# A change to a kernel

A Trainium2 kernel in raw Bass. Each change is traced through the code before it is run; then its result is given, and at the end why.

## The inputs

From the reference program:

~~~python
kernel_name = 'mk_flamingo_gated_d2_seqx_r8_3b70f5'
~~~

The reference program's inputs, by name, type and shape:

~~~text
x: float32 [32, 128, 128]
ctx_1024: float32 [32, 128, 128]
g_xattn: float32 [2]
g_ffn: float32 [2]
L0_xattn_ifgate_w: float32 [16, 384]
L0_xattn_ifgate_b: float32 [16]
L0_xattn_outnorm_w: float32 [128]
L0_ffn_W1: float32 [512, 128]
L0_ffn_b1: float32 [512]
L0_ffn_W2: float32 [128, 512]
L0_ffn_b2: float32 [128]
L1_ffn_gate_weight: float32 [8, 128]
L1_ffn_w1: float32 [8, 512, 128]
L1_ffn_b1: float32 [8, 512]
L1_ffn_w2: float32 [8, 128, 512]
L1_ffn_b2: float32 [8, 128]
~~~

## The kernel

This version passes the check below. Parts that the changes do not touch are left out, as marked.

~~~python
import math
from contextlib import ExitStack
import concourse.bass as bass
import concourse.mybir as mybir
F32 = mybir.dt.float32
BF16 = mybir.dt.bfloat16
I16 = mybir.dt.int16
I32 = mybir.dt.int32
U32 = mybir.dt.uint32
ALU = mybir.AluOpType
ACT = mybir.ActivationFunctionType
AX = mybir.AxisListType.X
P = 128
B = 32
D = 128
NH, DH = 8, 16
HID = 512
NC = HID // P
E = 8
G4 = B // 4
# ... lines 21 to 24 left out
LN_EPS, NORM_EPS, BACKEND_EPS = 1e-5, 1e-6, 5e-5
# ... lines 26 to 39 left out
LN_R = math.log(RADIX)
UP_W, DIAG_W, MEET_W = 1.079, 0.5395, 1.5
SLACK = 0.41
# ... lines 43 to 53 stand in the diff
            return stack.enter_context(nc.sbuf_tensor(name, shape, dt))
        def sem(name):
            return stack.enter_context(nc.semaphore(name))
        xs = sb("xs", [P, B, D])
        cs = sb("cs", [P, B, D])
        xn_w1 = sb("xn_w1", [P, B * D])
        kT_w2 = sb("kT_w2", [P, B * D])
        A = sb("A", [P, 16384])
# ... lines 62 to 64 left out
        PS = stack.enter_context(nc.psum_tensor("PS", [P, 8, 512], F32))
# ... lines 66 to 107 left out
        path = Bm[:, 0:4096].rearrange("p (b j) -> p b j", b=B)
        x4 = A[:, 0:4096].rearrange("p (b d) -> p b d", b=B)
        x4h = A[:, 4096:6144].bitcast(BF16)
        x4l = A[:, 6144:8192].bitcast(BF16)
        x4f = Bm[:, 8192:12288].rearrange("p (g t) -> p g t", g=G4)
# ... lines 113 to 115 left out
        w1h = xn_w1[:, 0:2048].bitcast(BF16).rearrange("p (e c t) -> p e c t", e=E, c=NC)
# ... lines 117 to 119 left out
        identf = sb("identf", [P, P])
# ... lines 121 to 123 left out
        iota2 = sb("iota2", [P, P])
# ... lines 125 to 132 left out
        pm = sb("pm", [P, 16])
        hneg = sb("hneg", [P, 8])
        hpos = sb("hpos", [P, 8])
        cst = sb("cst", [P, 8])
        bns = sb("bns", [P, B, 6])
        lnt = sb("lnt", [P, 8, B])
# ... lines 139 to 148 left out
        small_t = sb("small_t", [P, 92])
# ... lines 150 to 169 left out
        pathm = Bm[:, 4096:8192].rearrange("p (b j) -> p b j", b=B)
        hmm = sb("hmm", [P, 2, B])
        selw = A[:, 16000:16384].bitcast(BF16).rearrange("p (k n) -> p k n", k=3)
        eT = sb("eT", [P, 2, B])
        ec = sb("ec", [P, B])
# ... lines 175 to 186 left out
        cand, digit, base = seli[:, 4:7], seli[:, 8:11], seli[:, 12:15]
        ykept = Bm[:, 0:NS * 4096]
# ... lines 189 to 195 stand in the diff
            "out_cleared", "ld_ready", "sc_ready", "exp_done", "prod_done", "av_done", "ot_kept", "o_turned", "o_kept",
            "gain_ready", "norm_step", "onto_step", "osq_done", "osum_done", "root_step", "roots_ready", "weighted", "x2_ready",
            "mm_ready", "mm_turned", "mm_global", "mm_spread", "scale_ready", "x_scaled", "xq_ready",
            "xq_turned", "xqT_kept", "aw_in", "w_scaled", "wq_ready", "wq_turned", "wq_kept",
# ... lines 200 to 208 stand in the diff
        ctx_in = [sem(f"ctx_in{c}") for c in range(4)]
        raw_in = [sem(f"raw_in{c}") for c in range(4)]
        rows_in = x_in + ctx_in[:1]
        def bank(n, a=0, b=512):
            return PS[:, n, a:b]
        def bankb(n):
            return PS[:, n, 0:256].bitcast(BF16)
# ... lines 216 to 221 stand in the diff
            return (av_res if left else av)[:, :, 0:4]
        def flat(v, w):
# ... lines 224 to 230 left out
        def rep(ap, n):
            return ap.unsqueeze(1).to_broadcast([ap.shape[0], n, ap.shape[1]])
# ... lines 233 to 238 left out
        def spread_out(f):
            return f.rearrange("p (n j) -> p n j", j=4).unsqueeze(3).to_broadcast([P, 8, 4, DH])
        def last(ap, n):
            return ap.unsqueeze(2).to_broadcast([ap.shape[0], ap.shape[1], n])
# ... lines 243 to 254 left out
        def _(sp):
# ... lines 256 to 260 left out
            for c in range(4):
                sp.dma_start(xs[:, 8 * c:8 * c + 8], x[8 * c:8 * c + 8].rearrange("b t d -> t b d")).then_inc(x_in[c], 16)
                sp.dma_start(cs[:, 8 * c:8 * c + 8], ctx_[8 * c:8 * c + 8].rearrange("b t d -> t b d")).then_inc(ctx_in[c], 16)
                if c == 0:
                    for dst, src in small:
                        sp.dma_start(dst, src).then_inc(S["small_in"], 16)
            sp.wait_ge(S["consts_made"], 1)
            for copy in range(3):
                for k in range(4):
                    r = 32 * copy + 8 * k
                    sp.dma_start(b2blk[r:r + 8, k, :], m_b2).then_inc(S["b2_in"], 16)
# ... lines 272 to 288 left out
            for k, blk in enumerate([*range(NS, 3 * NS), *range(NS)]):
                sp.wait_ge(S["bias_added"], k + 1)
# ... lines 291 to 296 left out
        def _(pool):
            steps = [0]
            def link(ins):
                steps[0] += 1
                ins.then_inc(S["pool_step"], 1)
                pool.wait_ge(S["pool_step"], steps[0])
# ... lines 303 to 316 left out
            pool.affine_select(out=neg[:], in_=neg[:], compare_op=ALU.is_ge, fill=-BIG, base=0, pattern=line, channel_multiplier=-1).then_inc(S["consts_made"], 1)
            pool.wait_ge(S["consts_made"], 1)
            pool.tensor_copy(negs[0:64], neg[64:128]).then_inc(S["mask_swapped"], 1)
            pool.wait_ge(S["mask_swapped"], 1)
            pool.tensor_copy(negs[64:128], neg[0:64]).then_inc(S["mask_swapped"], 1)
            pool.wait_ge(S["mask_swapped"], 2)
            pool.wait_ge(S["consts_made"], 1)
# ... lines 324 to 357 left out
            link(pool.tensor_copy(less, identf[:]))
# ... lines 359 to 375 left out
            pool.memset(rr[:, 0:1], BIG)
            pool.memset(rt[0:HALF, 0, 0:1], 0.0).then_inc(S["rt_ready"], 1)
# ... lines 378 to 416 stand in the diff
                    for c in range(NC):
                        low(blk, e, c)
            b2f = b2blk[:].rearrange("p k d -> p (k d)")
            pool.wait_ge(S["b2_in"], 16 * 12)
            link(pool.tensor_copy(b2parts, b2f))
            pool.tensor_tensor(b2parts[64:96], b2f[64:96], b2parts[64:96], ALU.subtract).then_inc(S["b2_split"], 1)
        @block.scalar
        def _(act):
            steps = [0]
            def link(ins):
                steps[0] += 1
                ins.then_inc(S["act_step"], 1)
                act.wait_ge(S["act_step"], steps[0])
            def ln(n, halves=(0, 1)):
                for h in halves:
                    act.wait_ge(S["bn_done"], 2 * n + h + 1)
                    if n == 1 and h == 0:
                        w = slice(16 * h, 16 * h + 16)
                        link(act.activation(lnt[:, 5, w], lnt[:, 4, w], ACT.Ln, bias=cst[:, 0:1]))
                        act.activation(lnt[:, 7, w], lnt[:, 5, w], ACT.Exp, scale=-0.5).then_inc(S["ln_sqrt"], 1)
                        continue
                    act.activation(lnt[:, 5, 16 * h:16 * h + 16], lnt[:, 4, 16 * h:16 * h + 16], ACT.Sqrt, bias=cst[:, 0:1]).then_inc(S["ln_sqrt"], 1)
            act.sem_inc(S["h_gelu"], 4)
            act.preload_act_table_set("sqrt_and_others")
            def keep_ctx(g):
                act.wait_ge(S["c_turned"], g + 1)
                act.activation(kT[:, 512 * g:512 * g + 512], bank(2 + g % 2), ACT.Copy).then_inc(S["k_kept"], 1)
# ... lines 444 to 448 left out
            def keep_sums(n):
                act.wait_ge(S["gates_summed"], n + 1)
                act.activation(sums[:, n], bank(4 + n), ACT.Copy).then_inc(S["gates_kept"], 1)
# ... lines 452 to 466 left out
            act.wait_ge(S["small_in"], 16 * 9)
            act.activation(tg[:], tgr[:], ACT.Tanh).then_inc(S["tg_ready"], 1)
# ... lines 469 to 474 left out
            act.activation(nlf, nlf, ACT.Ln, bias=cst[:, 3:4]).then_inc(S["nlf_ready"], 1)
# ... lines 476 to 479 left out
            def cut(r, w, j):
# ... lines 481 to 486 left out
                act.activation(flat(side(av_cut, j), w), flat(rows_of(j, r == 1), w), ACT.Copy).then_inc(S["cut_done"], 1)
            def last_part(j):
                act.wait_ge(S["left_over"], 4 * j + 3)
                act.activation(flat(side(av_part, j), 0), flat(rows_of(j, True), 0), ACT.Identity, scale=pm[:, 4:5]).then_inc(S["part_ready"], 1)
# ... lines 491 to 498 left out
            act.activation(wtmp[:, HID:2 * HID], w2n, ACT.Identity, scale=qs[:, 3:4], bias=cst[:, 2:3]).then_inc(S["w_scaled"], 1)
# ... lines 500 to 504 left out
            def keep_turned(b):
# ... lines 506 to 508 left out
                act.activation(ot[:, b % 2].rearrange("p m t -> p (m t)"), bank(6, 0, 2 * P), ACT.Copy).then_inc(S["ot_kept"], 1)
            def keep(b):
# ... lines 511 to 514 left out
                act.activation(oall[:, b % 16, :].rearrange("p (j w) -> p j w", j=NH), own, ACT.Copy).then_inc(S["o_kept"], 1)
# ... lines 516 to 520 left out
            def roots(m):
                act.wait_ge(S["osum_done"], m + 1)
                f = lambda k: fin[:, k, 32 * m:32 * m + 32]
                if m == G4 - 1:
                    act.activation(f(0), f(1), ACT.Sqrt).then_inc(S["roots_ready"], 1)
# ... lines 526 to 529 left out
            for b in range(B):
                weights_exp(b, 0)
                weights_exp(b, 1)
                if b == 5:
                    act.wait_ge(S["power_ready"], 1)
                    act.activation(pwf[:], iota2[:], ACT.Exp, scale=0.5 * LN_R, bias=cst[:, 4:5]).then_inc(S["powers_made"], 1)
                    act.activation(pwh[:], iota2[:, 0:QC], ACT.Exp, scale=0.5 * LN_R, bias=pm[:, 10:11]).then_inc(S["powers_made"], 1)
# ... lines 537 to 563 left out
            for n in range(2):
                act.wait_ge(S["wq_turned"], n + 1)
                dst = w1q if n == 0 else w2q.rearrange("p c d -> p (c d)")
                act.activation(dst, bankb(5 + n), ACT.Copy).then_inc(S["wq_kept"], 1)
            act.activation(gwarm, cst[:, 0:1], ACT.Gelu)
            def scale_x(c):
# ... lines 570 to 572 left out
                act.activation(xqi[:, w], xn_w1[:, w], ACT.Copy, scale=qs[:, 8:9]).then_inc(S["x_scaled"], 1)
# ... lines 574 to 576 left out
            def keep_xqT(nb):
                act.wait_ge(S["xq_turned"], nb + 1)
                act.activation(xqT[:, 512 * nb:512 * nb + 512], bankb(nb % 2), ACT.Copy).then_inc(S["xqT_kept"], 1)
            def move_keys(nb):
# ... lines 581 to 584 left out
                act.activation(own[:, :, 1, ::-1], less_first[:, :, 1], ACT.Identity, bias=identf[:, 0:1]).then_inc(S["k_moved"], 1)
            keep_xqT(0)
            for nb in range(G4):
                if nb + 1 < G4:
                    keep_xqT(nb + 1)
                for c in range(NC):
                    act.wait_ge(S["ffn1_done"], NC * nb + c + 1)
                    act.activation(hid[:, c, 512 * nb:512 * nb + 512], bank(2 + c), ACT.Gelu, scale=qs[:, 12:13],
                                   bias=small_t[:, 80 + c:81 + c]).then_inc(S["gelu_done"], 1)
# ... lines 594 to 600 left out
            act.activation(aa[:], bank(6, 0, B), ACT.Copy).then_inc(S["csq_done"], 1)
            act.preload_act_table_set("sqrt_and_others")
            act.wait_ge(S["scale_ready"], 3)
            for nb in range(G4):
                part = (slice(2 if nb < 2 else 0, NC), slice(512 * nb, 512 * nb + 512))
                act.activation(hqi[:, *part], hid[:, *part], ACT.Copy, scale=qs[:, 16:17]).then_inc(S["h_scaled"], 1)
            ln(2, (0,))
            def keep_x3(g):
# ... lines 609 to 611 left out
                act.activation(xT2[:, g % 2, :], bank(g % 2), ACT.Copy, scale=-2.0).then_inc(S["x3T_kept"], 1)
            def root_distances(g):
                act.wait_ge(S["dsq_ready"], g + 1)
                own = slice(4 * g, 4 * g + 4)
                act.activation(rooted[0:HALF, own], dsq[0:HALF, own], ACT.Sqrt).then_inc(S["rooted_done"], 1)
                act.activation(rooted[HALF:P, own, ::-1], dsq[HALF:P, own], ACT.Sqrt).then_inc(S["rooted_done"], 1)
# ... lines 618 to 625 left out
            def pass_edges(e):
                s0, s1 = EACH * e, min(EACH * e + EACH, NSTEP - LAG)
                act.wait_ge(S["row_done"], s1)
                act.activation(rt[HALF:P, s0 + LAG + 1:s1 + LAG + 1, 0], rt[0:HALF, s0 + 1:s1 + 1, QC], ACT.Copy).then_inc(S["edge_kept"], 1)
            def move_codes(m):
                s0 = LAG + MOVE * m
                act.wait_ge(S["code_step"], 2 * (s0 + MOVE))
                act.activation(kb[0:HALF, MOVE * m:MOVE * m + MOVE, QC:P], kb[HALF:P, s0:s0 + MOVE, 0:QC], ACT.Copy).then_inc(S["w_moved"], 1)
# ... lines 634 to 639 left out
            act.activation(zt[:, 0:HALF], PS[0:HALF, 0, 0:HALF], ACT.Copy).then_inc(S["meet_kept"], 1)
            move_codes(MOVES - 2)
            act.wait_ge(S["meet_turned"], 2)
            act.activation(zt[:, HALF:P], PS[0:HALF, 1, 0:HALF], ACT.Copy).then_inc(S["meet_kept"], 1)
            move_codes(MOVES - 1)
            act.wait_ge(S["crossed"], 1)
            act.activation(ee[B:2 * B, HALF:HALF + 1], crossing[:, 3:4], ACT.Copy, scale=MEET_W).then_inc(S["enter_ready"], 1)
            def high(n):
                act.wait_ge(S["raw_turned"], n + 1)
                act.activation(weights(n)[0][:, n % E], four(bank(4 + n % 4)), ACT.Copy).then_inc(S["raw_kept"], 1)
            def rest(n):
                act.wait_ge(S["w_left"], n + 1)
                act.activation(weights(n)[1][:, n % E], four(bank(4 + n % 4)), ACT.Copy).then_inc(S["w_split"], 1)
            for n in range(2 * E + 1):
                if n < 2 * E:
# ... lines 655 to 675 stand in the diff
                    act.wait_ge(S["h_ready"], blk * (E * NC) + (e * NC + c + 1))
                    b1 = small_t[:, 48 + e * NC + c:49 + e * NC + c]
                    act.activation(hf[:, e % 2, c, :], bank(c), ACT.Gelu_apprx_tanh, bias=b1).then_inc(S["h_gelu"], 1)
# ... lines 679 to 700 stand in the diff
                for e in range(1, E):
                    gelu(blk, e)
                    keep_y(blk, e - 1)
                gelu(blk + 1, 0)
                keep_y(blk, E - 1)
            for e in range(1, E):
                gelu(NS, e)
                if e == 1:
                    act.wait_ge(S["gt_turned"], 1)
                    act.activation(gpT, bias_bank_b[0:96], ACT.Copy).then_inc(S["gt_kept"], 1)
                elif e <= 5:
                    for g in (2 * e - 4, 2 * e - 3):
                        act.wait_ge(S["gb_done"], g + 1)
                        act.activation(gbias[:, 512 * g:512 * g + 512], bank(6 + g % 2), ACT.Copy).then_inc(S["gb_kept"], 1)
            with act.Fori(NS + 1, G4) as blk:
                for e in range(E):
                    gelu(blk, e)
        @block.vector
        def _(dve):
            steps = [0]
            def link(ins):
                steps[0] += 1
                ins.then_inc(S["dve_step"], 1)
                dve.wait_ge(S["dve_step"], steps[0])
            def ts(out, a, s1, s2, op0, op1=ALU.bypass):
                return dve.tensor_scalar(out, a, s1, s2, op0, op1)
            def ln_stats(n, h):
# ... lines 728 to 735 left out
                dve.scalar_tensor_tensor(out=t(4), in0=t(2), scalar=1.0 / D, in1=t(6), op0=ALU.mult, op1=ALU.add).then_inc(S["bn_done"], 1)
            def ln_scales(n, h):
                w = slice(16 * h, 16 * h + 16)
                dve.wait_ge(S["ln_sqrt"], 2 * n + h + 1)
# ... lines 740 to 767 left out
            def spread(n):
                dve.wait_ge(S["mm_turned"], n + 1)
                link(dve.tensor_reduce(gq[0:2, 0:1], PS[0:2, 7, 0:P], AX, ALU.max))
                ts(gq[0:2, 2:4], identf[0:2, 0:2], gq[0:2, 0:1], None, ALU.mult).then_inc(S["mm_global"], 1)
# ... lines 772 to 783 left out
            dve.sem_inc(S["y_added"], 2)
# ... lines 785 to 788 left out
            dve.wait_ge(S["consts_made"], 1)
# ... lines 790 to 802 left out
            ts(pm[:, 10:11], pidx[:, 4:5], QC * LN_R, (0.5 - HALF) * LN_R + math.log(DIAG_W), ALU.mult, ALU.add).then_inc(S["power_ready"], 1)
# ... lines 804 to 816 left out
            for h in range(2):
# ... lines 818 to 822 left out
                if h == 0:
                    dve.wait_ge(S["small_turned"], 1)
                    link(dve.tensor_copy(small_t[:, 0:92], bank(6, 0, 92)))
                    dve.tensor_copy(gw[:, 0, 0:16], small_t[:, 0:16])
                    dve.tensor_tensor(gw[:, 1, 0:16], small_t[:, 16:32], small_t[:, 32:48], ALU.add).then_inc(S["small_kept"], 1)
                ln_scales(0, h)
                ln_apply(h, xs, xn)
            dve.wait_ge(S["small_kept"], 1)
# ... lines 831 to 851 left out
            dve.reciprocal(qs[:, 2:4], qs[:, 0:2]).then_inc(S["scale_ready"], 1)
# ... lines 853 to 939 left out
            for b in range(B):
# ... lines 941 to 951 left out
                if b == 0:
                    ts(wqb, wtmp, MAGIC, None, ALU.subtract).then_inc(S["wq_ready"], 1)
# ... lines 954 to 1008 left out
            first = xn_w1[:, 0:512]
# ... lines 1010 to 1132 left out
            meet(dve.scalar_tensor_tensor(out=m64, in0=tot, scalar=crossing[:, 0:1], in1=pwf[0:B], op0=ALU.is_le, op1=ALU.mult,
                                          accum_out=crossing[:, 1:2]), 5)
            dve.reciprocal(crossing[:, 3:4], crossing[:, 1:2]).then_inc(S["crossed"], 1)
            meet(dve.scalar_tensor_tensor(out=u64, in0=tot, scalar=crossing[:, 0:1], in1=w64, op0=ALU.is_le, op1=ALU.mult,
# ... lines 1137 to 1141 left out
            for i in reversed(range(HALF)):
                dve.scalar_tensor_tensor(out=rowm[:], in0=pwf[0:2 * B], scalar=ee[:, i + 1:i + 2], in1=kb[0:2 * B, i],
                                         op0=ALU.is_le, op1=ALU.mult, accum_out=ee[:, i:i + 1]).then_inc(S["track_done"], 1)
                dve.wait_ge(S["track_done"], HALF - i)
            dve.wait_ge(S["e_turned"], 1)
            ts(et, PS[0:HALF, 0, 0:P].bitcast(I32), LOG_A, LOG_B, ALU.mult, ALU.add).then_inc(S["track_logged"], 1)
            dve.wait_ge(S["e_turned"], 2)
            ends = bank(3, 0, 2 * B).rearrange("p (w b) -> p w b", w=2)
            link(dve.tensor_copy(eT[:, 0, :], ends[:, 0]))
            link(dve.tensor_tensor(ec[:], eT[:, 0, :], ends[:, 1], ALU.add))
            link(dve.tensor_tensor(eT[:, 1, :], eT[:, 0, :], ends[:, 1], ALU.subtract))
# ... lines 1153 to 1162 stand in the diff
                                         op0=ALU.mult, op1=ALU.add).then_inc(S["expanded_added"], 1)
            def stats(g):
                dve.wait_ge(S["expanded_added"], g + 1)
                for b in range(4 * g, 4 * g + 4):
# ... lines 1167 to 1173 stand in the diff
                link(dve.tensor_tensor(t(2), bns[:, w, 2], bns[:, w, 5], ALU.add))
                ts(t(3), t(0), -0.5, None, ALU.mult)
                link(dve.scalar_tensor_tensor(out=t(6), in0=t(1), scalar=0.25, in1=t(1), op0=ALU.mult, op1=ALU.mult))
                link(dve.scalar_tensor_tensor(out=t(4), in0=t(2), scalar=1.0 / D, in1=t(6), op0=ALU.mult, op1=ALU.add))
                link(ts(t(4), t(4), LN_EPS, None, ALU.add))
                ts(t(6), t(4), -0.5, None, ALU.mult)
                link(ts(t(7).bitcast(I32), t(4).bitcast(I32), -0.5, 1597463007.0, ALU.mult, ALU.add))
                for _ in range(3):
                    link(dve.tensor_tensor(t(5), t(7), t(7), ALU.mult))
# ... lines 1183 to 1225 stand in the diff
                dve.memset(digit[:, k:k + 1], k + 1)
            link(dve.memset(cand, 0))
            def count(k):
                return dve.tensor_scalar(selw[:, k, :], lgf, cand[:, k:k + 1].bitcast(F32), None, ALU.is_lt, ALU.add, accum_out=sel[:, k:k + 1])
            digits = lambda n: 3 if 0 < n < ROUNDS - 1 else 1
            def start_counts(n):
                for k in range(digits(n)):
                    ins = count(k)
                ins.then_inc(S["count_ready"], 1)
            def next_base(n):
                w = digits(n)
                return dve.scalar_tensor_tensor(out=base[:, 0:w], in0=digit[:, 0:w], scalar=SHIFT[n], in1=key.to_broadcast([P, w]),
                                                op0=ALU.logical_shift_left, op1=ALU.bitwise_xor)
            def round_end(n):
                w = digits(n)
                if n == 0:
                    dve.wait_ge(S["count_all"], 1)
# ... lines 1243 to 1249 left out
                dve.wait_ge(S["count_all"], n + 1)
# ... lines 1251 to 1256 left out
            def gates():
# ... lines 1258 to 1262 left out
                dve.tensor_tensor(gparts[:, :, 32:64], by_group, gparts[:, :, 0:32], ALU.subtract).then_inc(S["gl_ready"], 1)
# ... lines 1264 to 1266 left out
            def low_parts(blk, e):
                for c in range(NC):
                    dve.wait_ge(S["h_gelu"], blk * (E * NC) + (e * NC + c + 5))
                    dve.tensor_tensor(hl[:, e % 2, c, :], hf[:, e % 2, c, :], hh[:, e % 2, c, :], ALU.subtract).then_inc(S["h_low_dve"], 1)
# ... lines 1271 to 1279 left out
            def late_sum(j, e):
                for k in range(4):
                    if e:
                        dve.wait_ge(S["late_added"], j * (4 * E) + (4 * (e - 1) + k + 1))
# ... lines 1284 to 1286 left out
                    dve.scalar_tensor_tensor(out=row, in0=kept, scalar=gate, in1=row,
                                             op0=ALU.mult, op1=ALU.add).then_inc(S["late_added"], 1)
            def bias_sum(blk):
                rows = slice(512 * blk, 512 * blk + 512) if isinstance(blk, int) else bass.ds(blk * 512, 512)
                row = xs[:].rearrange("p b d -> p (b d)")[:, rows]
                dve.tensor_tensor(row, row, gbias[:, rows], ALU.add).then_inc(S["bias_added"], 1)
# ... lines 1293 to 1298 left out
            with dve.Fori(0, NS) as j:
                for half in range(2):
# ... lines 1301 to 1306 left out
                    dve.wait_ge(S["gb_kept"], G4)
                    dve.wait_ge(S["y_added"], blk * E + (E + 2))
                    bias_sum(blk)
            dve.wait_ge(S["late_added"], 4 * E * NS)
            for blk in range(NS):
                bias_sum(blk)
            for blk in range(3 * NS, G4):
                bias_sum(blk)
                dve.wait_ge(S["bias_added"], blk + 1)
# ... lines 1316 to 1322 left out
        def _(pe):
# ... lines 1324 to 1326 left out
            def spread(n):
                pe.wait_ge(S["mm_ready"], n + 1)
                pe.transpose(PS[0:2, 7, 0:P], mm[:, 0:2], identf[:]).then_inc(S["mm_turned"], 1)
                pe.wait_ge(S["mm_global"], n + 1)
                pe.matmul(bank(7, P, P + 2), ones[0:2, :], gq[0:2, 2:4], start=True, stop=True).then_inc(S["mm_spread"], 1)
            pe.sem_inc(S["y_ready"], 2)
            pe.wait_ge(S["consts_made"], 1)
            pe.wait_ge(S["small_in"], 16 * 9)
# ... lines 1335 to 1338 left out
            pe.transpose(bank(6, 84, 92), gw_n, identf[0:8, 0:8]).then_inc(S["small_turned"], 1)
# ... lines 1340 to 1354 left out
            def ctx_sums(n):
                pe.wait_ge(S["small_kept"], 1)
# ... lines 1357 to 1412 left out
            pe.wait_ge(S["mask_swapped"], 2)
# ... lines 1414 to 1538 left out
            for q in range(2):
                rows = slice(HALF * q, HALF * q + HALF)
                pe.wait_ge(S["row_done"], HALF + LAG * q)
                pe.transpose(PS[0:HALF, q, 0:HALF], rt[rows, HALF + LAG * q, 1:RTW], identf[rows, rows]).then_inc(S["meet_turned"], 1)
# ... lines 1543 to 1547 left out
            def turn_weights(n):
# ... lines 1549 to 1551 left out
                for c in range(NC):
                    ins = pe.matmul(bank(4 + n % 4, P * c, P * c + P), wraw[:, n % 4, P * c:P * c + P], identf[:],
# ... lines 1554 to 1564 left out
            pe.wait_ge(S["track_done"], HALF)
            pe.transpose(PS[0:HALF, 0, 0:HALF], ee[:, 1:HALF + 1], identf[0:2 * B, 0:2 * B])
            pe.transpose(PS[0:HALF, 0, HALF:P], ee[:, 0:HALF], identf[0:2 * B, 0:2 * B]).then_inc(S["e_turned"], 1)
            pe.wait_ge(S["track_logged"], 1)
            logs = et.rearrange("p (w c b) -> p w c b", w=2, c=2)
            pe.matmul(PS[0:HALF, 3, 0:2 * B], identf[HALF:P, HALF:P], logs[:, :, 0], start=True, stop=True)
# ... lines 1571 to 1618 stand in the diff
                    else:
                        pe.wait_ge(S["h_low_dve"], blk * (E * NC) + (e * NC + c + 1 - NS * E * NC))
                    for k in range(4):
                        o = bank(4 + e % 2, P * k, P * k + P)
                        t = slice(P * k, P * k + P)
                        pe.matmul(o, hh[:, e % 2, c, t], w2h[:, e, c, :], start=(c == 0 and k == 0), stop=False, skip_group_check=True)
                        pe.matmul(o, hh[:, e % 2, c, t], w2l[:, e, c, :], start=False, stop=False, skip_group_check=True)
                        ins = pe.matmul(o, hl[:, e % 2, c, t], w2h[:, e, c, :], start=False, stop=(c == NC - 1), skip_group_check=True)
                    if c == NC - 1:
# ... lines 1628 to 1635 stand in the diff
                    w = 1 if n in (0, ROUNDS - 1) else 3
                    pe.wait_ge(S["count_ready"], n + 1)
                    pe.matmul(bank(7, 0, w), ones[:], sel[:, 0:w], start=True, stop=True).then_inc(S["count_all"], 1)
# ... lines 1639 to 1643 left out
            def gated_bias(g):
                if g == 0:
                    pe.wait_ge(S["gt_kept"], 1)
                    pe.wait_ge(S["b2_split"], 1)
                if g >= 2:
# ... lines 1649 to 1671 stand in the diff
            outputs(0, E - 1)
            for blk in range(1, NS):
                for e in range(1, E):
                    hidden(blk, e)
                    outputs(blk, e - 1)
                hidden(blk + 1, 0)
                outputs(blk, E - 1)
            for e in range(1, E):
                hidden(NS, e)
# ... lines 1681 to 1683 left out
                outputs(NS, e - 1)
                if e == 1:
                    turn_gates()
            hidden(NS + 1, 0)
            outputs(NS, E - 1)
            pe.wait_ge(S["x4_split"], G4)
# ... lines 1690 to 1720 left out
~~~

## The check

Each version is built for the chip and then run in the instruction-level simulator with its race detector on. The run must end, and the outputs must be finite and agree with the reference within bounds. A version can fail by a data race, a semaphore race, a deadlock, NaN or inf, wrong values, a read of memory that it has not written, or a refusal by the build. The simulator fills memory that was never written with NaN and refuses most reads of bytes that still belong to an earlier tile.

## Change 1, to the kernel above

~~~diff
--- before.py
+++ after.py
@@ -43,11 +43,12 @@
 LOG_A = 2.0 / (2.0 ** 23 * math.log2(RADIX))
 LOG_B = 2.0 * (HALF - 0.5 + (0.043 - 127.0) / math.log2(RADIX))
 XCUTS = [(512, 1024), (1024, 2048), (2048, 3072), (3072, 4096)]
-SEARCH_AT = 36
+SEARCH_AT = 40
 SHIFT = [31] + [29 - 2 * n for n in range(15)] + [0]
 ROUNDS = len(SHIFT)
 COUNT_AT = {SEARCH_AT + (16 * n + 2) // 3: n for n in range(ROUNDS)}
 NS = 2
+LATE_PATHS = (2, 3, 4)
 def program(nc, x, ctx_, g_x, g_f, if_w, if_b, on_w, a_w1, a_b1, a_w2, a_b2, gate_w, m_w1, m_b1, m_w2, m_b2, out):
     with ExitStack() as stack:
         def sb(name, shape, dt=F32):
@@ -189,7 +190,7 @@
         gbias = Bm[:, NS * 4096:(NS + 1) * 4096]
         S = {n: sem(n) for n in (
             "pool_step", "dve_step", "act_step",
-            "consts_made", "mask_swapped", "small_in", "b2_in", "small_turned", "small_kept", "x4_stats", "tg_ready",
+            "consts_made", "mask_swapped", "small_in", "b2_in", "small_turned", "small_kept", "tg_ready",
             "csq_done", "aa_turned", "bn_done", "ln_sqrt", "ln_done", "shift_ready", "ln_half", "q_turned", "c_turned", "q_kept", "k_kept",
             "gates_summed", "gates_kept", "gates_turned", "gates_biased", "gates_capped", "nlf_ready", "cumsum_done", "a_ready", "a_turned",
             "m_ready", "m_turned", "m_tok_ready", "expnm_ready", "av_ready", "cut_done", "left_over", "part_ready", "mblk_ready", "vaug_ready",
@@ -200,9 +201,9 @@
             "ffn1_done", "gelu_done", "h_scaled", "hq_ready", "b2_added", "ffn2_done", "ffn2_added",
             "less_made", "k_less", "k_moved", "x3_normed", "x3T_turned", "x3T_kept", "dsum_done", "dsq_ready", "mirror_made", "rooted_done", "rows_stored", "rt_ready", "row_done", "min_done", "edge_kept",
             "power_ready", "powers_made", "code_step", "w_moved", "meet_turned", "meet_kept", "meet_done", "meet_step", "crossed", "enter_ready", "track_logged",
-            "track_done", "e_turned", "e_kept", "far_ready", "path_ready", "expanded", "expanded_added",
+            "track_done", "e_turned", "e_kept", "far_ready", "path_ready", "path_late", "expanded", "expanded_added",
             "raw_turned", "raw_kept", "w_left", "w_split",
-            "x4_scales", "x4_even", "x4_odd", "logits_kept", "x4_turned", "x4_kept", "x4_split", "logits_done", "count_ready", "count_all", "late_added", "bias_added", "gb_kept",
+            "x4_scales", "x4_even", "x4_odd", "x4_turned", "x4_kept", "x4_split", "logits_done", "count_ready", "count_all", "late_added", "bias_added", "gb_kept",
             "b2_split", "gl_ready", "gt_turned", "gt_kept", "gb_done", "h_ready", "h_gelu", "h_low_pool", "h_low_dve", "y_ready",
             "y_added", "stored")}
         x_in = [sem(f"x_in{c}") for c in range(4)]
@@ -216,6 +217,8 @@
         bias_bank_b = PS[:, 6, :].bitcast(BF16)
         def expansion_bank(g):
             return 2 + g if g in (2, 3) else 6 + g % 2
+        def turned_bank(g):
+            return 7 - g % 2 if g else 6
         def rows_of(j, left=False):
             if j:
                 return res_late if left else av_late
@@ -378,39 +381,25 @@
             for g in range(G4):
                 pool.wait_ge(S["ln_done"], 2 * G4 - 4 + g + 1)
                 pool.tensor_copy(xn[:, 4 * g:4 * g + 4, 0], lnt[:, 6, 4 * g:4 * g + 4]).then_inc(S["x3_normed"], 1)
+            def path_of(g):
+                pool.wait_ge(S["far_ready"], 4 * g + 4)
+                for b in range(4 * g, 4 * g + 4):
+                    ins = pool.tensor_scalar(path[:, b, :], pathm[:, b, :], eT[:, 1, b:b + 1], None, ALU.is_le)
+                ins.then_inc(S["path_late"], 1)
             def split_x4(g):
-                pool.wait_ge(S["x4_kept"], g + 1)
+                pool.wait_ge(S["x4_kept"], g + 2)
                 w = slice(512 * g, 512 * g + 512)
                 pool.tensor_tensor(x4l[:, w], x4f[:, g], x4h[:, w], ALU.subtract).then_inc(S["x4_split"], 1)
             def low(blk, e, c):
                 pool.wait_ge(S["h_gelu"], blk * (E * NC) + (e * NC + c + 5))
                 pool.tensor_tensor(hl[:, e % 2, c, :], hf[:, e % 2, c, :], hh[:, e % 2, c, :], ALU.subtract).then_inc(S["h_low_pool"], 1)
-            def x4_scales(p):
-                w = slice(8 * p, 8 * p + 8)
-                t = lambda k: lnt[:, k, w]
-                pool.wait_ge(S["x4_stats"], p + 1)
-                pool.tensor_tensor(t(0), bns[:, w, 1], bns[:, w, 4], ALU.add)
-                pool.tensor_tensor(t(1), bns[:, w, 1], bns[:, w, 4], ALU.subtract)
-                link(pool.tensor_tensor(t(2), bns[:, w, 2], bns[:, w, 5], ALU.add))
-                pool.tensor_scalar(t(3), t(0), -0.5, 0.0, ALU.mult, ALU.add)
-                pool.tensor_scalar(t(2), t(2), 4.0 / D, 4 * LN_EPS, ALU.mult, ALU.add)
-                link(pool.tensor_tensor(t(6), t(1), t(1), ALU.mult))
-                link(pool.tensor_tensor(t(4), t(2), t(6), ALU.add))
-                link(pool.tensor_tensor(t(7), t(4), pm[:, 13:14].to_broadcast([P, 8]), ALU.pow))
-                link(pool.tensor_tensor(t(5), t(7), t(7), ALU.mult))
-                link(pool.tensor_tensor(t(5), t(5), t(4), ALU.mult))
-                link(pool.tensor_scalar(t(5), t(5), -1.0, 3.0, ALU.mult, ALU.add))
-                link(pool.tensor_tensor(t(7), t(7), t(5), ALU.mult))
-                pool.tensor_tensor(t(1), t(3), t(7), ALU.mult).then_inc(S["x4_scales"], 1)
-            split_x4(0)
+            for g in LATE_PATHS:
+                path_of(g)
             for e in range(E):
-                if e <= 2:
-                    x4_scales(e + 1)
                 for c in range(NC):
                     low(0, e, c)
-                if e >= 3:
-                    split_x4(e - 2)
-            split_x4(G4 - 2)
+                if e >= 2:
+                    split_x4(e - 1)
             split_x4(G4 - 1)
             with pool.Fori(1, NS) as blk:
                 for e in range(E):
@@ -655,21 +644,20 @@
                     high(n)
                 if n >= 1:
                     rest(n - 1)
-            act.preload_act_table_set("gelu_apprx_tanh_and_others")
+            act.preload_act_table_set("sqrt_and_others")
             act.wait_ge(S["e_kept"], 1)
             def far(g):
                 for b in range(4 * g, 4 * g + 4):
-                    ins = act.activation(pathm[:, b, :], iota2[:], ACT.Abs, bias=ec[:, b:b + 1])
-                ins.then_inc(S["far_ready"], 1)
+                    act.activation(pathm[:, b, :], iota2[:], ACT.Abs, bias=ec[:, b:b + 1]).then_inc(S["far_ready"], 1)
             def x4_odd(g):
-                act.wait_ge(S["x4_scales"], g // 2 + 1)
+                act.wait_ge(S["x4_scales"], 1 if g < 6 else 2)
                 for b in range(4 * g, 4 * g + 4):
                     ins = act.activation(x4[:, b, :], xs[:, b, :], ACT.Identity, scale=lnt[:, 7, b:b + 1], bias=lnt[:, 1, b:b + 1])
                 ins.then_inc(S["x4_odd"], 1)
             def x4_keep(g):
                 act.wait_ge(S["x4_turned"], g + 1)
-                act.activation(x4h[:, 512 * g:512 * g + 512], bank(6 + g % 2), ACT.Copy)
-                act.activation(x4f[:, g], bank(6 + g % 2), ACT.Copy).then_inc(S["x4_kept"], 1)
+                act.activation(x4h[:, 512 * g:512 * g + 512], bank(turned_bank(g)), ACT.Copy)
+                act.activation(x4f[:, g], bank(turned_bank(g)), ACT.Copy).then_inc(S["x4_kept"], 1)
             def gelu(blk, e):
                 act.wait_ge(S["y_ready"], blk * E + (e + 1))
                 for c in range(NC):
@@ -679,22 +667,37 @@
             def keep_y(blk, e):
                 act.wait_ge(S["y_ready"], blk * E + (e + 3))
                 act.activation(ykept[:, bass.ds(blk * (512 * E) + e * 512, 512)], bank(4 + e % 2), ACT.Copy).then_inc(S["y_added"], 1)
-            for g in range(7):
+            for g in range(4):
                 far(g)
-            x4_odd(1)
-            x4_keep(0)
+            act.wait_ge(S["bn_done"], 7)
+            act.activation(lnt[:, 5, 0:4], lnt[:, 4, 0:4], ACT.Sqrt, bias=cst[:, 0:1]).then_inc(S["ln_sqrt"], 1)
+            far(4)
+            act.wait_ge(S["x4_turned"], 1)
+            act.activation(x4h[:, 0:512], bank(6), ACT.Copy).then_inc(S["x4_kept"], 1)
+            act.preload_act_table_set("gelu_apprx_tanh_and_others")
+            act.activation(x4f[:, 0], bank(6), ACT.Copy).then_inc(S["x4_kept"], 1)
+            gelu(0, 0)
+            for g in range(5, G4):
+                far(g)
+            gelu(0, 1)
+            keep_y(0, 0)
+            x4_odd(3)
+            gelu(0, 2)
             x4_keep(1)
-            far(7)
-            gelu(0, 0)
-            x4_odd(3)
-            for e in range(1, E):
+            x4_keep(2)
+            x4_odd(5)
+            keep_y(0, 1)
+            x4_keep(3)
+            x4_keep(4)
+            gelu(0, 3)
+            x4_odd(7)
+            x4_keep(5)
+            x4_keep(6)
+            keep_y(0, 2)
+            x4_keep(7)
+            for e in range(4, E):
                 gelu(0, e)
-                if e <= 3:
-                    x4_keep(2 * e)
-                    x4_keep(2 * e + 1)
                 keep_y(0, e - 1)
-                if e <= 2:
-                    x4_odd(2 * e + 3)
             gelu(1, 0)
             keep_y(0, E - 1)
             with act.Fori(1, NS) as blk:
@@ -1153,10 +1156,9 @@
             link(ts(eT[:, 1, :], eT[:, 1, :], 0.5, SLACK, ALU.mult, ALU.add))
             ts(ec[:], ec[:], pm[:, 11:12], pm[:, 12:13], ALU.mult, ALU.add).then_inc(S["e_kept"], 1)
             def path_of(g):
-                dve.wait_ge(S["far_ready"], g + 1)
                 for b in range(4 * g, 4 * g + 4):
-                    ins = ts(path[:, b, :], pathm[:, b, :], eT[:, 1, b:b + 1], None, ALU.is_le)
-                ins.then_inc(S["path_ready"], 1)
+                    dve.wait_ge(S["far_ready"], b + 1)
+                    ts(path[:, b, :], pathm[:, b, :], eT[:, 1, b:b + 1], None, ALU.is_le).then_inc(S["path_ready"], 1)
             def add_expanded(g):
                 dve.wait_ge(S["expanded"], g + 1)
                 dve.scalar_tensor_tensor(out=g4(xs, g), in0=four(bank(expansion_bank(g))), scalar=tg[:, 1:2], in1=g4(xs, g),
@@ -1167,7 +1169,18 @@
                     ins = dve.bn_stats(bns[:, b, :], xs[:, b, :])
                 return ins
             def first_scales():
-                w = slice(0, 8)
+                w = slice(0, 4)
+                t = lambda k: lnt[:, k, w]
+                dve.tensor_tensor(t(1), bns[:, w, 1], bns[:, w, 4], ALU.subtract)
+                dve.tensor_tensor(t(0), bns[:, w, 1], bns[:, w, 4], ALU.add)
+                link(dve.tensor_tensor(t(2), bns[:, w, 2], bns[:, w, 5], ALU.add))
+                link(dve.scalar_tensor_tensor(out=t(6), in0=t(1), scalar=0.25, in1=t(1), op0=ALU.mult, op1=ALU.mult))
+                dve.scalar_tensor_tensor(out=t(4), in0=t(2), scalar=1.0 / D, in1=t(6), op0=ALU.mult, op1=ALU.add).then_inc(S["bn_done"], 1)
+                ts(t(3), t(0), -0.5, None, ALU.mult)
+                dve.wait_ge(S["ln_sqrt"], 7)
+                link(dve.reciprocal(t(7), t(5)))
+            def x4_scales(g0, g1):
+                w = slice(4 * g0, 4 * g1 + 4)
                 t = lambda k: lnt[:, k, w]
                 dve.tensor_tensor(t(0), bns[:, w, 1], bns[:, w, 4], ALU.add)
                 dve.tensor_tensor(t(1), bns[:, w, 1], bns[:, w, 4], ALU.subtract)
@@ -1183,43 +1196,46 @@
                     link(dve.tensor_tensor(t(5), t(5), t(6), ALU.mult))
                     link(dve.scalar_tensor_tensor(out=t(7), in0=t(5), scalar=1.5, in1=t(7), op0=ALU.add, op1=ALU.mult))
                 dve.tensor_tensor(t(1), t(3), t(7), ALU.mult).then_inc(S["x4_scales"], 1)
-            def x4_even(g):
+            def x4_apply(g):
                 for b in range(4 * g, 4 * g + 4):
                     ins = dve.scalar_tensor_tensor(out=x4[:, b, :], in0=xs[:, b, :], scalar=lnt[:, 3, b:b + 1],
                                                    in1=lnt[:, 7, b:b + 1].to_broadcast([P, D]), op0=ALU.add, op1=ALU.mult)
-                ins.then_inc(S["x4_even"], 1)
+                    if g == 0:
+                        ins.then_inc(S["x4_even"], 1)
+                if g:
+                    ins.then_inc(S["x4_even"], 1)
             lgf = lg.rearrange("p b e -> p (b e)")
-            def keep_logits(g):
-                dve.wait_ge(S["logits_done"], g + 1)
-                ins = dve.tensor_copy(lgf[:, 4 * E * g:4 * E * g + 4 * E], bank(6 + g % 2, 0, 4 * E))
-                ins.then_inc(S["logits_kept"], 1)
             path_of(0)
             path_of(1)
             add_expanded(0)
-            stats(0)
+            link(stats(0))
+            first_scales()
+            x4_apply(0)
             add_expanded(1)
-            link(stats(1))
-            first_scales()
+            ins = stats(1)
+            dve.wait_ge(S["x4_kept"], 1)
+            dve.tensor_tensor(x4l[:, 0:512], bank(6), x4h[:, 0:512], ALU.subtract).then_inc(S["x4_split"], 1)
+            for g in range(2, 5):
+                add_expanded(g)
+                stats(g)
+            for g in range(5, G4):
+                path_of(g)
+            add_expanded(5)
+            link(stats(5))
+            x4_scales(1, 5)
             dve.wait_ge(S["x4_scales"], 1)
-            dve.sem_inc(S["x4_stats"], 1)
-            x4_even(0)
-            for g in range(2, 6):
-                path_of(g)
-            for p in range(1, G4 // 2):
-                add_expanded(2 * p)
-                add_expanded(2 * p + 1)
-                stats(2 * p)
-                stats(2 * p + 1).then_inc(S["x4_stats"], 1)
-                keep_logits(2 * p - 2)
-                keep_logits(2 * p - 1)
-                if p == 1:
-                    path_of(6)
-                    path_of(7)
-                dve.wait_ge(S["x4_scales"], p + 1)
-                x4_even(2 * p)
-            keep_logits(G4 - 2)
-            keep_logits(G4 - 1)
-            dve.wait_ge(S["logits_kept"], G4)
+            x4_apply(1)
+            x4_apply(2)
+            x4_apply(4)
+            add_expanded(6)
+            stats(6)
+            add_expanded(7)
+            link(stats(7))
+            x4_scales(6, 7)
+            dve.wait_ge(S["x4_scales"], 2)
+            x4_apply(6)
+            dve.wait_ge(S["logits_done"], 1)
+            link(dve.tensor_copy(lgf, bank(7, 0, B * E)))
             dve.memset(key, 0)
             dve.memset(ones32, 0xFFFFFFFF)
             for k in range(3):
@@ -1571,48 +1587,69 @@
             pe.matmul(PS[HALF:P, 3, 0:2 * B], flip, logs[:, :, 1], start=True, stop=True).then_inc(S["e_turned"], 1)
             pe.wait_ge(S["w_split"], 2 * E)
             def expand(g):
-                pe.wait_ge(S["path_ready"], g + 1)
-                if g >= 4:
-                    pe.wait_ge(S["logits_kept"], g - 3)
+                if g in LATE_PATHS:
+                    pe.wait_ge(S["path_late"], g - LATE_PATHS[0] + 1)
+                elif g:
+                    pe.wait_ge(S["path_ready"], 4 * g + 4 - (4 * len(LATE_PATHS) if g > LATE_PATHS[0] else 0))
+                if g == 4:
+                    pe.wait_ge(S["x4_kept"], 2)
+                    pe.wait_ge(S["x4_split"], 1)
+                if g >= 5:
+                    pe.wait_ge(S["expanded_added"], 2 if g == 5 else g - 1)
                 for k in range(4):
                     b = 4 * g + k
+                    if g == 0:
+                        pe.wait_ge(S["path_ready"], k + 1)
                     ins = pe.matmul(bank(expansion_bank(g), P * k, P * k + P), path[:, b, :], cs[:, b, :], start=True, stop=True)
                 ins.then_inc(S["expanded"], 1)
             def turn_x4(g):
-                pe.wait_ge(S["x4_odd" if g % 2 else "x4_even"], g // 2 + 1)
-                pe.wait_ge(S["expanded_added"], min(g + 3, G4) if g >= 2 else g + 1)
-                if g >= G4 - 2:
-                    pe.wait_ge(S["logits_kept"], g - 1)
+                if g in (3, 5, 7):
+                    pe.wait_ge(S["x4_odd"], g // 2)
+                elif g:
+                    pe.wait_ge(S["x4_even"], 4 + (1, 2, 0, 3, 0, 4)[g - 1] if g < 6 else 8)
+                if g in (1, 2):
+                    pe.wait_ge(S["expanded_added"], 9 - g)
+                elif g > 2:
+                    pe.wait_ge(S["x4_kept"], g)
+                else:
+                    pe.wait_ge(S["expanded_added"], 1)
                 for k in range(4):
-                    ins = pe.transpose(bank(6 + g % 2, P * k, P * k + P), x4[:, 4 * g + k, :], identf[:])
+                    if g == 0:
+                        pe.wait_ge(S["x4_even"], k + 1)
+                    ins = pe.transpose(bank(turned_bank(g), P * k, P * k + P), x4[:, 4 * g + k, :], identf[:])
                 ins.then_inc(S["x4_turned"], 1)
-            def logits(g):
-                pe.wait_ge(S["x4_kept"], g + 1)
-                for k in range(4):
-                    b = 4 * g + k
-                    ins = pe.matmul(bank(6 + g % 2, E * k, E * k + E), x4f[:, g, P * k:P * k + P], small_t[:, 84:92], start=True, stop=True)
+            def logits():
+                pe.wait_ge(S["x4_kept"], G4 + 1)
+                for b in range(B):
+                    g, k = b // 4, b % 4
+                    ins = pe.matmul(bank(7, E * b, E * b + E), x4f[:, g, P * k:P * k + P], small_t[:, 84:92], start=True, stop=True)
                 ins.then_inc(S["logits_done"], 1)
             expand(0)
             expand(1)
+            expand(2)
             turn_x4(0)
-            turn_x4(1)
-            expand(2)
-            expand(3)
             def hidden(blk, e):
                 xw = slice(512 * blk, 512 * blk + 512) if isinstance(blk, int) else bass.ds(blk * 512, 512)
-                if isinstance(blk, int) and e == 0:
+                first = isinstance(blk, int) and blk == e == 0
+                if first:
+                    pe.wait_ge(S["x4_kept"], 1)
+                    for c in range(NC):
+                        pe.matmul(bank(c), w1h[:, e, c, :], x4h[:, xw], start=True, stop=False)
+                    pe.wait_ge(S["x4_split"], 1)
+                elif isinstance(blk, int) and e == 0:
                     pe.wait_ge(S["x4_split"], blk + 1)
                 for c in range(NC):
                     pe.wait_ge(S["h_gelu"], blk * (E * NC) + (e * NC + c + 1))
-                    pe.matmul(bank(c), w1h[:, e, c, :], x4h[:, xw], start=True, stop=False)
+                    if not first:
+                        pe.matmul(bank(c), w1h[:, e, c, :], x4h[:, xw], start=True, stop=False)
                     pe.matmul(bank(c), w1h[:, e, c, :], x4l[:, xw], start=False, stop=False)
                     pe.matmul(bank(c), w1l[:, e, c, :], x4h[:, xw], start=False, stop=True).then_inc(S["h_ready"], 1)
                     if isinstance(blk, int):
                         counts(blk, 8 * e + c)
-                        if blk == e == 0 and c >= 2:
-                            logits(c - 2)
             def outputs(blk, e):
                 pe.wait_ge(S["y_added"], blk * E + (e + 1))
+                if isinstance(blk, int) and blk == 0 and e < 2:
+                    pe.wait_ge(S["expanded_added"], e + 3)
                 for c in range(NC):
                     if isinstance(blk, int) and blk < NS:
                         pe.wait_ge(S["h_low_pool"], blk * (E * NC) + (e * NC + c + 1))
@@ -1628,8 +1665,6 @@
                         ins.then_inc(S["y_ready"], 1)
                     if isinstance(blk, int):
                         counts(blk, 8 * e + 8 + 4 + c)
-                        if blk == 0 and e <= 2 and c in (1, 2):
-                            logits(2 * e + 1 + c)
             def counts(blk, place):
                 n = COUNT_AT.get(8 * E * blk + place)
                 if n is not None:
@@ -1649,23 +1684,28 @@
                     pe.wait_ge(S["gb_kept"], g - 1)
                 pe.matmul(bank(6 + g % 2), gpT[:, P * g:P * g + P], b2parts, start=True, stop=True).then_inc(S["gb_done"], 1)
             hidden(0, 0)
+            expand(3)
             expand(4)
+            hidden(0, 1)
             expand(5)
-            hidden(0, 1)
-            turn_x4(2)
-            turn_x4(3)
             outputs(0, 0)
             expand(6)
             expand(7)
             hidden(0, 2)
+            turn_x4(1)
+            turn_x4(2)
+            outputs(0, 1)
+            turn_x4(3)
             turn_x4(4)
+            hidden(0, 3)
             turn_x4(5)
-            outputs(0, 1)
-            hidden(0, 3)
             turn_x4(6)
+            outputs(0, 2)
             turn_x4(7)
-            outputs(0, 2)
-            for e in range(4, E):
+            hidden(0, 4)
+            logits()
+            outputs(0, 3)
+            for e in range(5, E):
                 hidden(0, e)
                 outputs(0, e - 1)
             hidden(1, 0)
~~~

### Trace

1. The hunks, in order.
   - `SEARCH_AT` 36 to 40 moves the count matmuls (bank 7); `LATE_PATHS = (2, 3, 4)` is new.
   - The semaphore tuple drops `x4_stats` and `logits_kept` and adds `path_late`. `turned_bank` is new: 6 for g=0, 6 for odd g, 7 for even g.
   - Pool gains `path_of` for groups 2 to 4 and loses `x4_scales` and `split_x4(0)`. The other splits wait for `x4_kept` g+2.
   - ACT preloads the sqrt table, increments `far_ready` per batch, splits keep(0) into two increments, and reorders its tail.
   - DVE makes paths 0, 1, 5, 6, 7, takes over the scales, applies groups 0, 1, 2, 4, 6, makes `x4l` of group 0 from bank 6, and copies all logits once.
   - PE gets new waits, one `logits()`, an early set of matmuls in `hidden(0,0)`, and a new order.

2. Path counts. DVE increments `path_ready` per batch: 8 after groups 0 and 1, then 12, 16, 20 for 5, 6, 7. `expand(1)` waits 8; `expand(5)` waits 24-12=12; `expand(7)` waits 32-12=20. Pool's `path_late` reaches 1, 2, 3 for groups 2, 3, 4, against waits of 1, 2, 3. These match.

3. Is Pool's operand `eT[:, 1, b:b+1]` available and legal? Pool waits `far_ready` 12, 16, 20. ACT increments that after `e_kept`, which DVE gives after the linked write of `eT`. All operands are in SBUF, so Pool may touch them. The call leaves out op1; nothing printed shows this refused.

4. First scales. `ln` numbers `bn_done` and `ln_sqrt` as 2n+h+1, so n=2, h=1 gives 6. The new increments give 7, and both sides wait for 7. The second half of `ln(2)` is in left-out lines. `t(3)` precedes the linked reciprocal on DVE's queue, whose completion is waited for. `x4_scales(1,5)` covers batches 4 to 23, and `(6,7)` covers 24 to 31. ACT's groups 3 and 5 wait 1, and group 7 waits 2. Closed.

5. `x4_even`: group 0 gives 4, then groups 1, 2, 4, 6 give 5, 6, 7, 8. PE's tuple gives 4+1=5, 4+2=6, 4+3=7, and 8 for group 6. `x4_odd` gives 1, 2, 3 for groups 3, 5, 7, equal to g//2. Each agrees.

6. Reuse of banks 4 to 7 for the expansions. `expand(4)` puts bank 6 to use after `x4_kept` 2 and `x4_split` 1. `expand(5)` takes bank 7 after `expanded_added` 2, `expand(6)` takes bank 6 after 5, and `expand(7)` takes bank 7 after 6. `outputs(0,0)` takes bank 4 after 3, and `outputs(0,1)` takes bank 5 after 4. `turn_x4(1)` waits 8. `turn_x4(2)` waits only 7 for bank 7, which needs 8, but PE has already waited for 8. Closed by PE's program order.

7. Reuse by the turns. Group 0 leaves `x4_kept` at 2 and each later group adds one. Turn 3 (bank 6) waits 3, which is keep(1); turn 4 (bank 7) waits 4, keep(2); turn 7 (bank 6) waits 7, keep(5). Logits wait 9, all kept. The count matmul at place 40 is issued in `hidden(0,5)`, after logits, and its `count_ready` follows DVE's copy of bank 7.

8. Can different increments meet a wait on `x4_split`? DVE gives the first. Pool's `split_x4(1)` needs `x4_kept` 3, hence turn 1, which PE issues after waiting `x4_split` 1 in `hidden(0,0)`. The next increments are all Pool's, ending at 8. No ambiguity.

9. Is there a cycle? PE's `hidden(0,0)` needs `x4_kept` 1 and DVE's `x4l`, both after turn 0. `expand(4)` needs far(4), which ACT issues before keep(0). `expand(5)` needs far(5), after gelu(0,0), whose inputs are already issued. keep_y(0,0) needs outputs(0,0); keep 1 and 2 need turns 1 and 2, after DVE adds 6 and 7, whose expansions are issued. keep_y(0,1) needs outputs(0,1), before turns 3 and 4. outputs(0,3) waits `y_added` 4, which is keep_y(0,1). Pool's split(1) follows low(0,2), supplied by gelu(0,2). All advance.

10. `ykept` overlaps `path` and `pathm`. keep_y(0,e) overwrites path group e only after outputs(0,e). Expansions 0 to 5 precede outputs(0,0), and 6 and 7 precede outputs(0,1), so every reader is finished. Block 1 over `pathm` comes later still.

11. Who reads bank 6 after turn 0? ACT issues `act.activation(x4h[:, 0:512], bank(6), ACT.Copy).then_inc(S["x4_kept"], 1)`, a table preload, then `act.activation(x4f[:, 0], bank(6), ACT.Copy).then_inc(S["x4_kept"], 1)`. DVE executes `dve.wait_ge(S["x4_kept"], 1)` and then `dve.tensor_tensor(x4l[:, 0:512], bank(6), x4h[:, 0:512], ALU.subtract)`. At `x4_kept` = 1 the `x4h` bytes are complete, but the second ACT read is still to come. Does a wait separate it from DVE's read? ACT waits for nothing between the two copies, and DVE does not wait for 2. Both are full reads of 512 columns by 128 partitions of one bank.

12. Is a pair of reads harmless? "PSUM — Partial Sum Buffer" in the Trainium skill says that ScalarE and VectorE reads of the same bank and quadrant at once raise a collision and can return wrong data. The table preload only tends to delay ACT. DVE also has `add_expanded(1)` and four `bn_stats` before its wait, so its read can begin late and meet ACT's second copy. Before the change both PSUM reads were ACT's, and Pool formed `x4l` from SBUF. PE is held off correctly, as step 6 shows, but these two reads are not ordered.

13. Weighing. Counts, overwrites and progress close on the printed lines. The standing fault is the unordered ACT and DVE read of bank 6, a bank conflict. If the detector counts only pairs with a write, or the table load keeps the two apart, the version passes. The forecast is a bank conflict, held with moderate doubt.

Verdict before the run: it fails with a data race (chance of passing: 50 in 100).

### Result

The version failed with a data race.

~~~text
PsumBankConflict: PSUM bank conflict (core 0): DVE READ(PS) and the earlier Activation READ(PS) both use PSUM bank 6, partitions 0-31, and nothing orders them: the earlier instruction is Activation instruction #437 and engine DVE is only synchronized with Activation instructions through #436.
Prior Instruction I-1436 : ACT Activation out=[dt.float32@Bm_set+8192:[[14848, 128], [1, 512]]] in=[dt.float32@PS_set+3072:[[4096, 128], [1, 512]], 0, 1, 0] func=ActivationFunctionType.Copy  update:S[x4_kept]++1
Current Instruction I-3648 : DVE TensorTensor wait:S[x4_kept]>=1 out=[dt.bfloat16@A_set+12288:[[32768, 128], [1, 512]]] in=[dt.float32@PS_set+3072:[[4096, 128], [1, 512]], dt.bfloat16@A_set+8192:[[32768, 128], [1, 512]]] op=AluOpType.subtract  update:S[x4_split]++1
Prior Instruction Traceback:
  File 
~~~

## Trying a fix

Step 11 found it: Activation #437 (I-1436, the `x4f` copy) and DVE I-3648 (the `x4l` subtract) both read bank 6, and DVE's `x4_kept` wait of 1 covers ACT only through #436. Raising it to 2 orders them and keeps DVE's early split.

~~~diff
--- before.py
+++ after.py
@@ -1214,5 +1214,5 @@
             add_expanded(1)
             ins = stats(1)
-            dve.wait_ge(S["x4_kept"], 1)
+            dve.wait_ge(S["x4_kept"], 2)
             dve.tensor_tensor(x4l[:, 0:512], bank(6), x4h[:, 0:512], ALU.subtract).then_inc(S["x4_split"], 1)
             for g in range(2, 5):
~~~

Count 2 arrives when ACT's second copy of bank 6 completes, so DVE reads the bank alone. That copy waits for nothing after the first, so no cycle appears. Count 3 needs turn 1, which needs DVE's later adds, so the wait is unambiguous. PE still starts on `x4h` at 1 and withholds `expand(4)` until `x4_split` 1. The remaining risk is a second fault that the first hid, perhaps on left-out lines. Chance of passing: 85 in 100.

The patched version passed the check.

The run confirms that `x4_kept` 2 removes the conflict; the patched version was not run on a chip. It cures the fault: ACT's second read completes before DVE's begins. It gives up the subtraction's chance to run during the table preload and before the second copy, while PE's `x4h` matmuls may still start at 1. Reading `x4f[:, 0]` from SBUF instead of bank 6 would need the same wait of 2.

## Why change 1 failed

The rule comes from the message and from the PSUM page of the Trainium skill: two engines on one bank and quadrant at once collide, even when both only read. Before the change DVE did not read this bank for the split: ACT made both copies in queue order, and Pool subtracted `x4h` from `x4f` in SBUF.

On a chip the skill page gives error 1004 and mostly wrong data for colliding readers. Whether these two reads would overlap in time there is not run.

The trace in hindsight. The forecast was right. Step 11 decided it, with step 12 supplying the read-against-read rule. The result settles the doubt in step 13: the detector does count two reads, and the table preload between the ACT copies orders nothing. Step 4 left the second half of `ln(2)` to unprinted lines; the patched version, which keeps those counts of 7, bears the numbering out in the simulator.

To carry over. When a read of a PSUM bank moves to another engine, check that it is ordered, before or after, against every access another engine makes to the same bank and quadrant, reads included, and not only against the instruction whose result is consumed.
